# A change to a kernel

A Trainium2 kernel in raw Bass. Each change is traced through the code before it is run; then its result is given, and at the end why.

## The inputs

From the reference program:

~~~python
kernel_name = 'mk_conv_attn_hybrid_d2_conv_nchw512_r4_4478a4'
~~~

The reference program's inputs, by name, type and shape:

~~~text
x: float32 [2, 128, 16, 16]
L0_conv_log_A: float32 [16]
L0_conv_dt_w: float32 [16]
L0_conv_dt_b: float32 []
L0_conv_ln_w: float32 [16, 16]
L0_conv_ln_b: float32 [16, 16]
L1_attn_w_qkv: float32 [384, 128]
L1_attn_w_out: float32 [128, 128]
L1_attn_b_out: float32 [128]
~~~

## The kernel

This version passes the check below. Parts that the changes do not touch are left out, as marked.

~~~python
import math
from contextlib import ExitStack
import concourse.bass as bass
from concourse import mybir
F32 = mybir.dt.float32
F16 = mybir.dt.float16
BF16 = mybir.dt.bfloat16
U32 = mybir.dt.uint32
I32 = mybir.dt.int32
ALU = mybir.AluOpType
ACT = mybir.ActivationFunctionType
AX_X = mybir.AxisListType.X
P = 128
B, C, HW = 2, 128, 256
D = 16
HALVES = HW // P
NT = B * HALVES
ROWS = P // D
GROUP = C // 32
HEADS, HD = 8, 16
HG = 4
NG = B * HEADS // HG
VW = 32
EPS = 1e-5
FIELD = 1 << 16
DECAY = -math.log(0.9)
LO, OUT_LO, SHL, SHR = 16, 32, 39, 40
WIN = 4
LN_EXP_SET = 6
WARM_X, WARM_Z, WARM_SCAN, WARM_PV, WARM_OUT = 9, 1, 5, 5, 7
SHIFT_UNIT = 256.0
SHIFT_PAIR = 1.4451980835487744e+17
SP_CAP = 30.0
def conv_attn_ffn(nc, x, log_A, dt_w, dt_b, ln_w, ln_b, w_qkv, w_out, b_out, out):
    with ExitStack() as ctx:
        def sb(name, shape, dt=F32):
            return ctx.enter_context(nc.sbuf_tensor(name, shape, dt))
        def sem(name):
            return ctx.enter_context(nc.semaphore(name))
        x_sb = sb("x_sb", [P, B, HW])
        wqkv_sb = sb("wqkv_sb", [P, 3, P])
        wout_sb = sb("wout_sb", [P, P])
        wout_pad = sb("wout_pad", [P, 2, HG, VW])
        params = sb("params", [5, P])
        loga_bc = sb("loga_bc", [P, D])
        dtb_bc = sb("dtb_bc", [P, 1])
        bout_bc = sb("bout_bc", [P, P])
        wT = sb("wT", [P, 3, P])
        woutT = sb("woutT", [P, 2, P])
        pcol = sb("pcol", [P, 5])
        dtw_blocks = sb("dtw_blocks", [P, ROWS])
# ... lines 52 to 57 left out
        ident = sb("ident", [P, P])
        ident16 = sb("ident16", [P, P], F16)
        group_avg = sb("group_avg", [P, P])
        row_mask = sb("row_mask", [P, ROWS])
        qmk = sb("qmk", [P, HW], F16)
        index_less_16 = sb("index_less_16", [P, D])
        iota_i = sb("iota_i", [P, D])
# ... lines 65 to 98 left out
        qT, kT = stacks[:, 0, :, :], stacks[:, 1, :, :]
# ... lines 100 to 102 left out
        probs = sb("probs", [P, B * HEADS, HALVES, HW])
        pvq = sb("pvq", [P, NG, HW // VW, VW])
        rsum = sb("rsum", [P, NG, HW // VW])
        on = sb("on", [P, NG, HW // VW, VW])
# ... lines 107 to 117 left out
        neg_fm = sb("neg_fm", [P, NT])
        above = sb("above", [P, NT, SHR + 1])
        t3 = sb("t3", [P, NT, C])
        lift = sb("lift", [P, NT])
        turn = sb("turn", [P, NT])
        active = sb("active", [P, NT])
# ... lines 124 to 130 left out
        field = sb("field", [P, NT, 2], U32)
        mask_at = sb("mask_at", [P, 2])
        hot_at = sb("hot_at", [P, 2, D])
        hot = sb("hot", [P, NT, 2, D])
        ident2 = sb("ident2", [P, P], F16)
        eq2 = sb("eq2", [P, NT, 2, VW + WIN], F16)
        warm = sb("warm", [P, 512], BF16)
        y_sb = sb("y_sb", [P, B, HW])
        ps = ctx.enter_context(nc.psum_tensor("ps", [P, 8, 512], F32))
        xhT_ps, aT_ps, y0T_ps = ps[:, 0:2, 0:HW], ps[:, 2:6:2, 0:HW], ps[:, 3:6:2, 0:HW]
        w_ps = ps[:, 6, :]
        g_ps = ps[:, 7, 0:6].rearrange("p (b k) -> p b k", k=3)
        pcol_ps = ps[:, 5, 0:5]
        xcT_ps = ps[:, 2:6:2, 0:HW]
        z_ps = [ps[:, 3, HW + D * b:HW + D * (b + 1)] for b in range(B)]
        kb_ps = ps[:, 5, HW:HW + D]
        xtT_ps = ps[:, 0:6:5, 0:HW]
        qkv_ps = ps[:, 2:6, :]
        stacks_ps = [ps[:, bank, :].bitcast(F16).rearrange("p (o a t) -> p o a t", o=2, a=2) for bank in (6, 7, 6, 6)]
        s1_ps = [ps[:, 0, :], ps[:, 1, :]]
        s2_ps = [ps[:, 2:4, :], ps[:, 4:6, :]]
        woutT_ps = ps[:, 7, 0:2 * P]
        mT_ps = ps[:, 7, 0:HW // 2].bitcast(F16)
        pv_ps = [ps[:, bank, 0:HW] for bank in (6, 6, 6, 7)]
        proj_ps = [ps[:, 0, 0:HW].rearrange("p (t c) -> p t c", c=C), ps[:, 0:2, HW:HW + C]]
        y_ps = [ps[:, 4, 0:HW].rearrange("p (t c) -> p t c", c=C), ps[:, 4:6, HW:HW + C]]
        s_x = sem("x_in")
        s_wqkv, s_wout, s_params, s_bc, s_bout = sem("wqkv_in"), sem("wout_in"), sem("params_in"), sem("bc_in"), sem("bout_in")
        s_ident, s_gavg, s_consts, s_pad = sem("ident"), sem("gavg"), sem("consts"), sem("pads")
        s_pool = sem("pool_step")
        s_dve = sem("dve_step")
        s_act = sem("act_step")
        s_gst, s_gps, s_rsin, s_rs = sem("gstats"), sem("gavg_done"), sem("rs_in"), sem("rs_ready")
        s_y0c, s_negmu, s_xcv, s_xca, s_y0 = sem("y0_coefs"), sem("negmu"), sem("xc_dve"), sem("xc_act"), sem("y0_ready")
        s_xcTp, s_xcT, s_diag, s_kb = sem("xcT_done"), [sem(f"xcT{b}_ready") for b in range(B)], sem("diag_ready"), sem("kb_done")
        s_ones, s_zr = sem("ones_ready"), sem("z_ready")
        s_xhT, s_y0T, s_pcolT, s_wTp = sem("xhT_done"), sem("y0T_done"), sem("pcolT_done"), sem("wT_done")
        s_pcol, s_dtw, s_wT, s_ela = sem("pcol_ready"), sem("dtw_ready"), sem("wT_ready"), sem("expA_ready")
        s_xnv, s_xna, s_z = sem("xn_dve"), sem("xn_act"), sem("z_done")
        s_kz = sem("key_zeros")
        s_wmean, s_wc = sem("weight_means"), sem("centred_weights")
        s_warm = sem("warm_ready")
        s_scan, s_tst = sem("scan_done"), sem("tstats_ready")
# ... lines 174 to 182 left out
        s_s1, s_max, s_mp, s_mT = sem("s1_done"), sem("max_ready"), sem("mparts_ready"), sem("mT_done")
        s_mre, s_mro = sem("even_shifts"), sem("odd_shifts")
        s_s2, s_exp, s_pv, s_oT = sem("s2_done"), sem("exp_done"), sem("pv_done"), sem("oT_ready")
        s_pvq, s_rsum, s_on = sem("pvq_ready"), sem("rsum_ready"), sem("on_ready")
        s_wpad, s_wo, s_woT = sem("wout_padded"), sem("woutT_done"), sem("woutT_ready")
        s_proj, s_t2 = sem("proj_done"), sem("t2_ready")
        s_nfm, s_eqz = sem("t3_coefs"), sem("one_hots_zeroed")
        s_above, s_hot = sem("channels_tested"), sem("hot_fields_ready")
        s_fst = sem("last_fstats")
        s_t1b, s_fmv, s_frs = sem("t1b_ready"), sem("fvar_ready"), sem("frs_ready")
# ... lines 193 to 195 left out
        def twice(v):
            return v.rearrange("p (h d) -> p h d", d=HD).unsqueeze(2).broadcast_to([P, HEADS, 2, HD])
        def tiles(b):
            return range(HALVES * b, HALVES * (b + 1))
        def group_stacks(g, e):
            b, pair = g // 2, 2 * (g % 2)
            return stacks[:].rearrange("p o (a e) t -> p o a e t", e=2)[:, :, pair:pair + 2, e, HW * b:HW * (b + 1)]
        @block.sync
        def _(sp):
            xv = x.rearrange("b c h w -> c b (h w)")
            sp.dma_start(x_sb[:], xv).then_inc(s_x, 16)
            sp.dma_start(wqkv_sb[:], w_qkv.rearrange("(k p) h -> p k h", p=P)).then_inc(s_wqkv, 16)
            sp.dma_start(wout_sb[:], w_out).then_inc(s_wout, 16)
            yv = out.rearrange("b c h w -> c b (h w)")
            for b in range(B):
                sp.wait_ge(s_y[b], (1, HALVES)[b])
                sp.dma_start(yv[:, b, :], y_sb[:, b, :]).then_inc(s_out, 16)
            sp.wait_ge(s_out, 16 * B)
        @block.gpsimd
        def _(pool):
            given = {}
            def link(*many, s=s_pool):
                for ins in many:
                    given[s] = given.get(s, 0) + 1
                    ins.then_inc(s, 1)
                pool.wait_ge(s, given[s])
# ... lines 222 to 248 left out
            pool.wait_ge(s_diag, B)
            qv, kv = (m.rearrange("p (g a e) t -> p g a e t", a=2, e=2) for m in (qT, kT))
            for e in range(2):
                free = slice(P // 2 * (1 - e), P // 2 * (2 - e))
                pool.wait_ge(s_kz, e + 1)
                if e == 0:
                    pool.wait_ge(s_xnv, HALVES)
                    pool.wait_ge(s_wmean, 1)
                    pool.tensor_tensor(wc[:], wqkv_sb[:], wmean[:].unsqueeze(2).broadcast_to([P, 3, P]), ALU.subtract)\
                        .then_inc(s_wc, 1)
                    pool.wait_ge(s_wc, 1)
                for a in range(2):
                    row = P // 2 * (1 - e) + VW * a
                    link(pool.memset(kv[row:row + 2, :, a, e, :].bitcast(F32), SHIFT_PAIR), s=s_pad)
                link(pool.memset(qT.rearrange("p (a e) t -> p a e t", e=2)[free, :, e, :].bitcast(F32), 0.0), s=s_pad)
            def second_lows(t):
                pool.wait_ge(s_lo, t + 1)
                low = parts[:, t, :, :, 3, :]
                slot = parts[:, t, 0, :, 2, :]
                both = bass.AP(slot.tensor, slot.offset, [slot.ap[0], [HEADS * 4 * HD - HD, 2], [4 * HD, HEADS], [1, HD]])
                pool.tensor_copy(both, low).then_inc(s_dup, 1)
            second_lows(0)
            second_lows(1)
            pool.wait_ge(s_trs, 2)
            for t in tiles(1):
                pool.tensor_scalar(xt[:, t, :], t1[:, t, :], tmv[:, t, 0:1], trs[:, t:t + 1],
                                   ALU.subtract, ALU.mult).then_inc(s_xt, 1)
            pool.wait_ge(s_dup, 2)
            pool.wait_ge(s_xt, 2)
            link(pool.memset(wout_pad[:], 0.0))
            pool.wait_ge(s_wout, 16)
            pool.tensor_copy(wout_pad[:].rearrange("p g j w -> p (g j) w")[:, :, 0:HD],
                             wout_sb[:].rearrange("p (h d) -> p h d", d=HD)).then_inc(s_wpad, 1)
            link(pool.memset(mparts[:].bitcast(F32), 0.0), s=s_pad)
            pool.wait_ge(s_wpad, 1)
            link(pool.iota(qmk[:], pattern=[[1, HW]], base=0, channel_multiplier=-1,
                           allow_small_or_imprecise_dtypes=True))
            link(pool.tensor_scalar(qmk[:], qmk[:], 0.0, 0.0, ALU.max, ALU.add), s=s_consts)
            link(pool.iota(iota_i[:], pattern=[[1, D]], base=0, channel_multiplier=0,
                      allow_small_or_imprecise_dtypes=True), s=s_consts)
            link(pool.iota(index_less_16[:], pattern=[[1, D]], base=-D, channel_multiplier=0,
                      allow_small_or_imprecise_dtypes=True), s=s_consts)
            for k in range(2):
                link(pool.tensor_scalar(hot_at[:, k, :], iota_i[:], float(FIELD << 4 * k), 2.0, ALU.mult, ALU.add),
                     s=s_consts)
                link(pool.memset(mask_at[:, k:k + 1], float((FIELD << 4 * k) * (D - 1) + 2)), s=s_consts)
            link(pool.memset(flip[:].bitcast(F32), 0.0), s=s_consts)
            link(pool.tensor_scalar(ident2[:], ident16[:], 2.0, 0.0, ALU.mult, ALU.add), s=s_consts)
            pool.memset(eq2[:], 0.0).then_inc(s_eqz, 1)
            second_lows(2)
            second_lows(3)
            pool.wait_ge(s_bout, 16)
            for b in range(B):
                pool.wait_ge(s_t1, b + 1)
                for t in tiles(b):
                    pool.tensor_tensor(t1b[:, t, :], t1[:, t, :], bout_bc[:], ALU.add).then_inc(s_t1b, 1)
            for g in range(NG - 1):
                pool.wait_ge(s_rsum, g + 1)
                pool.tensor_tensor(on[:, g, :, :], pvq[:, g, :, :],
                                   rsum[:, g, :].unsqueeze(2).broadcast_to([P, HW // VW, VW]), ALU.mult)\
                    .then_inc(s_on, 1)
            for b in range(B):
                ts = slice(HALVES * b, HALVES * (b + 1))
                if b == 1:
                    pool.wait_ge(s_rsum, NG)
                    pool.tensor_tensor(on[:, NG - 1, :, :], pvq[:, NG - 1, :, :],
                                       rsum[:, NG - 1, :].unsqueeze(2).broadcast_to([P, HW // VW, VW]), ALU.mult)\
                        .then_inc(s_on, 1)
                pool.wait_ge(s_frs, b + 1)
                link(pool.tensor_scalar(neg_frs[:, ts], frs[:, ts], -1.0, 0.0, ALU.mult, ALU.add),
                     pool.tensor_scalar(one_frs[:, ts], frs[:, ts], 1.0, 0.0, ALU.add, ALU.add))
                pool.tensor_tensor(neg_fm[:, ts], fmv[:, ts, 0], neg_frs[:, ts], ALU.mult).then_inc(s_nfm, 1)
                pool.wait_ge(s_above, b + 1)
                link(pool.tensor_scalar(lift[:, ts], above[:, ts, SHL], 0.5, 0.5, ALU.mult, ALU.add))
                pool.tensor_tensor(hot[:, ts, :, :], hot_at[:].unsqueeze(1).broadcast_to([P, HALVES, 2, D]),
                                   lift[:, ts].unsqueeze(2).unsqueeze(3).broadcast_to([P, HALVES, 2, D]), ALU.mult)\
                    .then_inc(s_hot, 1)
        @block.scalar
        def _(act):
            act.add_instruction(mybir.InstLoadActFuncSet(name=nc.get_next_instruction_name(),
                                                         act_func_set_id=LN_EXP_SET, ins=[], outs=[]))
            lw = ln_w.rearrange("(t a) d -> t (a d)", t=HALVES)
            lb = ln_b.rearrange("(t a) d -> t (a d)", t=HALVES)
            act.dma_start(params[0:2, :], lw).then_inc(s_params, 16)
            act.dma_start(params[2:4, :], lb).then_inc(s_params, 16)
            act.dma_start(params[4:5, :].rearrange("p (r d) -> p r d", d=D),
                          dt_w.rearrange("(a r d) -> a r d", a=1, r=1).broadcast_to([1, ROWS, D]))\
               .then_inc(s_params, 16)
            act.dma_start(loga_bc[:], log_A.rearrange("(a d) -> a d", a=1).broadcast_to([P, D])).then_inc(s_bc, 16)
            act.dma_start(dtb_bc[:], dt_b.broadcast_to([P, 1])).then_inc(s_bc, 16)
            act.dma_start(bout_bc[:], b_out.rearrange("(a d) -> a d", a=1).broadcast_to([P, P])).then_inc(s_bout, 16)
            steps = [0]
            def link(ins):
                steps[0] += 1
                ins.then_inc(s_act, 1)
                act.wait_ge(s_act, steps[0])
            act.wait_ge(s_pcolT, 1)
            act.copy(pcol[:], pcol_ps).then_inc(s_pcol, 1)
# ... lines 347 to 351 left out
            link(act.activation(rs_ln[:], rs_in[:], ACT.Ln))
            act.activation(rs[:], rs_ln[:], ACT.Exp, scale=-0.5).then_inc(s_rs, 1)
            act.wait_ge(s_bc, 32)
            act.activation(exp_loga[:], loga_bc[:], ACT.Exp).then_inc(s_ela, 1)
            def y0_part(b):
                act.wait_ge(s_y0c, 2)
                act.activation(y0[:, b, :], x_sb[:, b, :], ACT.Identity, bias=neg_ms[:, b:b + 1],
                               scale=one_s[:, b:b + 1]).then_inc(s_y0, 1)
            y0_part(0)
            act.wait_ge(s_min, 1)
            link(act.activation(sp_exp[:], sp_min[:], ACT.Exp))
            act.activation(sp_ln[:], sp_exp[:], ACT.Ln, bias=1.0).then_inc(s_spl, 1)
            act.wait_ge(s_spa, 1)
            for b in range(B):
                act.activation(decay[:, b, :, :], sp_a[:, b, :].unsqueeze(2).broadcast_to([P, D, D]),
                               ACT.Exp, scale=-1.0).then_inc(s_dec, 1)
            y0_part(1)
            act.wait_ge(s_pcol, 1)
            act.wait_ge(s_xhT, 2)
            for h in range(HALVES):
                act.activation(xn[:, HALVES + h, :], xhT_ps[:, 1, P * h:P * (h + 1)], ACT.Identity,
                               bias=pcol[:, 2 + h:3 + h], scale=pcol[:, h:h + 1]).then_inc(s_xna, 1)
            act.wait_ge(s_wTp, 1)
            act.mul(wT[:, 0, :], w_ps[:, 0:P], 1.0 / (math.sqrt(HD) * DECAY)).then_inc(s_wT, 1)
            act.copy(wT[:, 1:3, :], w_ps[:, P:3 * P].rearrange("p (k h) -> p k h", k=2)).then_inc(s_wT, 1)
            def by_channel(b):
                act.wait_ge(s_xtTp, b + 1)
                act.copy(xtT[:, HW * b:HW * (b + 1)], xtT_ps[:, b, :]).then_inc(s_xtT, 1)
            def high_parts(t):
                act.wait_ge(s_qkv, t + 1)
                if t < HALVES:
                    act.activation(parts[:, t, :, :, 0, :].rearrange("p o h d -> p (o h) d"),
                                   qkv_ps[:, t, 0:2 * P].rearrange("p (g d) -> p g d", d=HD), ACT.Identity,
                                   scale=trs[:, t:t + 1]).then_inc(s_hi0, 1)
                    return
                act.copy(parts[:, t, 0, :, 0:2, :], twice(qkv_ps[:, t, 0:P])).then_inc(s_hi, 1)
                act.copy(parts[:, t, 1, :, 0:4:2, :], twice(qkv_ps[:, t, P:2 * P])).then_inc(s_hi, 1)
            def second_highs(t):
                act.wait_ge(s_hi0, t + 1)
                slot = parts[:, t, 0, :, 1, :]
                both = bass.AP(slot.tensor, slot.offset, [slot.ap[0], [HEADS * 4 * HD + HD, 2], [4 * HD, HEADS], [1, HD]])
                act.copy(both, parts[:, t, :, :, 0, :]).then_inc(s_hi1, 1)
            by_channel(0)
            for b in range(B):
                act.wait_ge(s_tmv, 2 * b + 2)
                link(act.activation(tln[:, 2 * b:2 * b + 2], tmv[:, 2 * b:2 * b + 2, 1], ACT.Ln, bias=EPS))
                act.activation(trs[:, 2 * b:2 * b + 2], tln[:, 2 * b:2 * b + 2], ACT.Exp, scale=-0.5)\
                   .then_inc(s_trs, 1)
                if b == 0:
# ... lines 401 to 405 left out
            def v_part(t):
                act.wait_ge(s_lo, t + 1)
                if t == 0:
                    act.wait_ge(s_pad, 1)
                values = qkv_ps[:, t, 2 * P:3 * P].rearrange("p (h d) -> p h d", d=HD)
                if t < HALVES:
                    act.activation(v_aug[:, t, :, 0:HD], values, ACT.Identity, scale=trs[:, t:t + 1]).then_inc(s_v, 1)
                else:
                    act.copy(v_aug[:, t, :, 0:HD], values).then_inc(s_v, 1)
            def even_stacks(g):
                act.wait_ge(s_stacks, g + 1)
                if g == 0:
                    for a in range(2):
                        act.copy(group_stacks(g, 0)[0:P // 2, :, a, :], stacks_ps[g][0:P // 2, :, a, :])\
                           .then_inc(s_even0, 1)
                    return
                act.copy(group_stacks(g, 0)[0:P // 2], stacks_ps[g][0:P // 2]).then_inc(s_even, 1)
            def even_shifts(g):
                act.wait_ge(s_mT, g + 1)
                act.copy(qT.rearrange("p (a e) t -> p a e t", e=2)[P // 2:P, 2 * (g % 2):2 * (g % 2) + 2, 0,
                                                                      HW * (g // 2):HW * (g // 2 + 1)],
                         mT_ps[P // 2:P, :].unsqueeze(1).broadcast_to([P // 2, 2, HW])).then_inc(s_mre, 1)
            def token_scale(b):
                act.wait_ge(s_fmv, 2 * b + 2)
                link(act.activation(fln[:, 2 * b:2 * b + 2], fmv[:, 2 * b:2 * b + 2, 1], ACT.Ln, bias=EPS))
                act.activation(frs[:, 2 * b:2 * b + 2], fln[:, 2 * b:2 * b + 2], ACT.Exp, scale=-0.5)\
                   .then_inc(s_frs, 1)
            def plus_normalised(b):
                act.wait_ge(s_nfm, b + 1)
                for t in tiles(b):
                    act.activation(t3[:, t, :], t2[:, t, :], ACT.Identity, bias=neg_fm[:, t:t + 1],
                                   scale=one_frs[:, t:t + 1]).then_inc(s_t3, 1)
            def exponentials(c):
                act.wait_ge(s_s2, c + 1)
                act.activation(probs[:, 2 * c:2 * c + 2, :, :].rearrange("p h k q -> p (h k q)"),
                               s2_ps[c % 2].rearrange("p a n -> p (a n)"), ACT.Exp, scale=DECAY)\
                   .then_inc(s_exp, 1)
            even_stacks(0)
            by_channel(1)
            even_stacks(1)
            high_parts(2)
            v_part(0)
            v_part(1)
            high_parts(3)
            act.wait_ge(s_wo, 1)
            act.copy(woutT[:].rearrange("p g c -> p (g c)"), woutT_ps).then_inc(s_woT, 1)
            v_part(2)
            v_part(3)
            even_shifts(0)
            even_stacks(2)
            exponentials(0)
            even_stacks(3)
            exponentials(1)
            for g in range(1, NG):
                even_shifts(g)
                if g == NG - 1:
                    token_scale(0)
                exponentials(2 * g)
                exponentials(2 * g + 1)
            plus_normalised(0)
            token_scale(1)
            act.wait_ge(s_yT, HALVES)
            act.copy(y_sb[:, 0, :].rearrange("p (t c) -> p t c", c=P), y_ps[0]).then_inc(s_y[0], 1)
            plus_normalised(1)
            act.wait_ge(s_yT, HALVES + 1)
            act.copy(y_sb[:, 1, 0:P], y_ps[1][:, 0, :]).then_inc(s_y[1], 1)
        @block.vector
        def _(dve):
            steps = [0]
            def link(*many):
                for ins in many:
                    steps[0] += 1
                    ins.then_inc(s_dve, 1)
                dve.wait_ge(s_dve, steps[0])
            dve.memset(warm[:], 0.0).then_inc(s_warm, 1)
            for e in range(2):
                free = slice(P // 2 * (1 - e), P // 2 * (2 - e))
                dve.memset(kT.rearrange("p (a e) t -> p a e t", e=2)[free, :, e, :], 0.0).then_inc(s_kz, 1)
            dve.memset(ones[:], 1.0).then_inc(s_ones, 1)
            dve.wait_ge(s_x, 16)
            link(*[dve.bn_stats(cst[:, b, :], x_sb[:, b, :]) for b in range(B)])
            link(*[dve.bn_aggr(cmv[:, b, 0:2], cst[:, b, :]) for b in range(B)])
            dve.tensor_scalar(negmu[:], cmv[:, :, 0], -1.0, None, ALU.mult).then_inc(s_negmu, 1)
            for b in range(B):
                dve.scalar_tensor_tensor(cmv[:, b, 2:3], cmv[:, b, 0:1], cmv[:, b, 0:1], cmv[:, b, 1:2],
                                         ALU.mult, ALU.add).then_inc(s_gst, 1)
            dve.tensor_scalar(xc[:, 0, :], x_sb[:, 0, :], cmv[:, 0, 0:1], None, ALU.subtract).then_inc(s_xcv, 1)
            dve.wait_ge(s_gps, 1)
            link(dve.tensor_copy(gmv[:], g_ps))
            link(*[dve.scalar_tensor_tensor(negvar[:, b:b + 1], gmv[:, b, 0:1], gmv[:, b, 0:1], gmv[:, b, 2:3],
                                            ALU.mult, ALU.subtract) for b in range(B)])
            link(dve.tensor_scalar(rs_in[:, 0, :], negvar[:], -1.0, EPS, ALU.mult, ALU.add))
            dve.scalar_tensor_tensor(rs_in[:, 1, :], rs_in[:, 0, :], EPS, cmv[:, :, 1], ALU.mult, ALU.add)\
               .then_inc(s_rsin, 1)
            dve.wait_ge(s_xcTp, 2)
            dve.tensor_copy(xcT[:, 1, :], xcT_ps[:, 1, :]).then_inc(s_xcT[1], 1)
            dve.wait_ge(s_rs, 1)
            dve.tensor_scalar(one_s[:], rs[:, 0, :], 1.0, None, ALU.add).then_inc(s_y0c, 1)
            dve.scalar_tensor_tensor(neg_ms[:], gmv[:, :, 0], -1.0, rs[:, 0, :], ALU.mult, ALU.mult)\
               .then_inc(s_y0c, 1)
# ... lines 506 to 517 left out
            def norm_channels(h):
                dve.wait_ge(s_pcol, 1)
                dve.wait_ge(s_xhT, 1)
                dve.tensor_scalar(xn[:, h, :], xhT_ps[:, 0, P * h:P * (h + 1)], pcol[:, h:h + 1], pcol[:, 2 + h:3 + h],
                                  ALU.mult, ALU.add).then_inc(s_xnv, 1)
            norm_channels(0)
            dve.wait_ge(s_spl, 1)
# ... lines 525 to 529 left out
            def scan(b):
                dve.wait_ge(s_aT, b + 1)
                dve.wait_ge(s_xna if b else s_xnv, 2)
                for t in tiles(b):
                    dve.tensor_tensor_scan(hs[:, t, :], aT_ps[:, b, P * (t % 2):P * (t % 2 + 1)], xn[:, t, :], 0.0,
                                           ALU.mult, ALU.add).then_inc(s_scan, 1)
            def add_y0(b):
                dve.wait_ge(s_y0T, b + 1)
                dve.wait_ge(s_scan, 2 * b + 2)
                dve.tensor_tensor(t1[:, 2 * b:2 * b + 2, :], y0T_ps[:, b, :].rearrange("p (t c) -> p t c", c=C),
                                  hs[:, 2 * b:2 * b + 2, :], ALU.add).then_inc(s_t1, 1)
                dve.wait_ge(s_t1, b + 1)
                for t in tiles(b):
                    dve.bn_stats(tst[:, t, :], t1[:, t, :]).then_inc(s_tst, 1)
            def aggregate(b):
                for t in tiles(b):
                    dve.wait_ge(s_tst, t + 1)
                    dve.bn_aggr(tmv[:, t, :], tst[:, t, :]).then_inc(s_tmv, 1)
# ... lines 548 to 567 left out
            def odd_stacks(g):
                dve.wait_ge(s_stacks, g + 1)
                if g == 0:
                    for a in range(2):
                        dve.tensor_copy(group_stacks(g, 1)[P // 2:P, :, a, :], stacks_ps[g][P // 2:P, :, a, :])\
                           .then_inc(s_odd0, 1)
                    return
                dve.tensor_copy(group_stacks(g, 1)[P // 2:P], stacks_ps[g][P // 2:P]).then_inc(s_odd, 1)
            def odd_shifts(g):
                dve.wait_ge(s_mT, g + 1)
                dve.tensor_copy(qT.rearrange("p (a e) t -> p a e t", e=2)[0:P // 2, 2 * (g % 2):2 * (g % 2) + 2, 1,
                                                                             HW * (g // 2):HW * (g // 2 + 1)],
                                mT_ps[0:P // 2, :].unsqueeze(1).broadcast_to([P // 2, 2, HW])).then_inc(s_mro, 1)
            def by_query(g):
                dve.wait_ge(s_pv, g + 1)
                dve.transpose(pvq[:, g, :, :].rearrange("p a w -> p (a w)"), pv_ps[g]).then_inc(s_pvq, 1)
            def invert(g):
                dve.wait_ge(s_pvq, g + 1)
                dve.reciprocal(rsum[:, g, :], pvq[:, g, :, HD]).then_inc(s_rsum, 1)
            def by_dim(g):
                dve.wait_ge(s_on, g + 1)
                dve.transpose(oT[:, g, :], on[:, g, :, :].rearrange("p a w -> p (a w)")).then_inc(s_oT, 1)
            def residual(b):
                if b == 1:
                    for t in tiles(1):
                        dve.wait_ge(s_proj, t)
                        dve.wait_ge(s_t1b, t + 1)
                        dve.tensor_tensor(t2[:, t, :], proj_ps[1][:, t - HALVES, :], t1b[:, t, :], ALU.add)\
                           .then_inc(s_t2, 1)
                        dve.wait_ge(s_t2, t)
                        dve.bn_stats(fst[:, t, :], t2[:, t, :]).then_inc(s_fst, 1)
                    return
                dve.wait_ge(s_proj, b + 1)
                dve.wait_ge(s_t1b, 2 * b + 2)
                dve.tensor_tensor(t2[:, 2 * b:2 * b + 2, :], proj_ps[b],
                                  t1b[:, 2 * b:2 * b + 2, :], ALU.add).then_inc(s_t2, 1)
            def token_stats(b):
                dve.wait_ge(s_t2, b + 1)
                if b == 0:
                    link(*[dve.bn_stats(fst[:, t, :], t2[:, t, :]) for t in tiles(b)])
                for t in tiles(b):
                    if b == 1:
                        dve.wait_ge(s_fst, t - 1)
                    dve.bn_aggr(fmv[:, t, :], fst[:, t, :]).then_inc(s_fmv, 1)
            def find_channels(b):
                ts = slice(HALVES * b, HALVES * (b + 1))
                dve.wait_ge(s_fmv, 2 * b + 2)
                link(dve.tensor_tensor(centred[:, ts, :], t2[:, ts, 0:SHR + 1],
                                       fmv[:, ts, 0].unsqueeze(2).broadcast_to([P, HALVES, SHR + 1]), ALU.subtract),
                     dve.tensor_scalar(bar[:, ts], fmv[:, ts, 1], EPS, 0.25, ALU.add, ALU.mult))
                link(dve.scalar_tensor_tensor(raised[:, ts, :], centred[:, ts, :], 0.0, centred[:, ts, :],
                                              ALU.max, ALU.mult))
                dve.tensor_tensor(above[:, ts, :], raised[:, ts, :],
                                  bar[:, ts].unsqueeze(2).broadcast_to([P, HALVES, SHR + 1]), ALU.is_gt)\
                   .then_inc(s_above, 1)
                dve.wait_ge(s_above, b + 1)
                one = above[:, ts, LO:LO + D]
                windows = bass.AP(one.tensor, one.offset, [one.ap[0], one.ap[1], [WIN, 3], [1, D]])
                link(dve.tensor_tensor(cand[:, ts, :, :], windows,
                                       index_less_16[:].unsqueeze(1).unsqueeze(1).broadcast_to([P, HALVES, 3, D]),
                                       ALU.mult),
                     dve.tensor_scalar(flip[:, ts, 2], above[:, ts, SHL], 15.0, None, ALU.add),
                     dve.scalar_tensor_tensor(turn[:, ts], above[:, ts, SHR], 0.5, above[:, ts, SHL], ALU.mult, ALU.max))
                link(dve.tensor_reduce(first[:, ts, :], cand[:, ts, :, :], AX_X, ALU.min),
                     dve.tensor_tensor(active[:, ts], turn[:, ts], above[:, ts, 0], ALU.mult))
            def look_up(b):
                ts = slice(HALVES * b, HALVES * (b + 1))
                link(dve.scalar_tensor_tensor(idx[:, ts, :], first[:, ts, :].bitcast(U32), 15, flip[:, ts, :],
                                              ALU.bitwise_and, ALU.bitwise_xor),
                     dve.tensor_tensor(mask[:, ts, :], mask_at[:].unsqueeze(1).broadcast_to([P, HALVES, 2]),
                                       active[:, ts].unsqueeze(2).broadcast_to([P, HALVES, 2]), ALU.mult))
                link(dve.scalar_tensor_tensor(val[:, ts], idx[:, ts, 1], 16.0, idx[:, ts, 0], ALU.mult, ALU.add))
                link(dve.tensor_tensor(shifted[:, ts], val[:, ts], idx[:, ts, 2], ALU.logical_shift_left))
            def one_hots(b):
                ts = slice(HALVES * b, HALVES * (b + 1))
                link(dve.scalar_tensor_tensor(field[:, ts, :], shifted[:, ts].unsqueeze(2).broadcast_to([P, HALVES, 2]), 3,
                                              mask[:, ts, :], ALU.bitwise_or, ALU.bitwise_and))
                dve.wait_ge(s_eqz, 1)
                dve.wait_ge(s_hot, b + 1)
                dve.tensor_tensor(eq2[:, ts, :, 0:D], hot[:, ts, :, :],
                                  field[:, ts, :].unsqueeze(3).broadcast_to([P, HALVES, 2, D]), ALU.is_equal)\
                   .then_inc(s_eq2, 1)
            def largest(h):
# ... lines 651 to 653 left out
                dve.tensor_reduce(negmax[:, g, :, quadrant], s1_ps[h % 2].rearrange("p (q k) -> p q k", q=HALVES),
                                  AX_X, ALU.max, negate=True).then_inc(s_max, 1)
                if h % HG == HG - 1:
                    dve.wait_ge(s_max, h + 1)
# ... lines 658 to 678 left out
            largest(7)
            odd_stacks(3)
            largest(8)
            odd_shifts(1)
            largest(9)
            by_query(0)
            largest(10)
            invert(0)
            largest(11)
            largest(12)
            by_dim(0)
            odd_shifts(2)
            largest(13)
            by_query(1)
            invert(1)
            largest(14)
            by_dim(1)
            largest(15)
            residual(0)
            odd_shifts(3)
            token_stats(0)
            by_query(2)
            invert(2)
            dve.wait_ge(s_consts, 9)
            find_channels(0)
            by_dim(2)
            look_up(0)
            by_query(3)
            invert(3)
            by_dim(3)
            one_hots(0)
            residual(1)
            token_stats(1)
            find_channels(1)
            look_up(1)
            one_hots(1)
            dve.wait_ge(s_yT, NT)
            dve.tensor_copy(y_sb[:, 1, P:HW], y_ps[1][:, 1, :]).then_inc(s_y[1], 1)
        @block.tensor
        def _(pe):
            def keep_warm(n, bank=0):
                for _ in range(n):
                    pe.matmul(ps[:, bank, :], warm[:, 0:P], warm[:], start=True, stop=True)
            pe.wait_ge(s_warm, 1)
            keep_warm(WARM_X)
            pe.wait_ge(s_ident, 1)
            pe.wait_ge(s_params, 48)
            pe.transpose(pcol_ps, params[:], ident[0:5, 0:5]).then_inc(s_pcolT, 1)
            pe.wait_ge(s_gavg, 2)
            pe.wait_ge(s_gst, B)
            pe.matmul(g_ps, group_avg[:], cmv[:], start=True, stop=True).then_inc(s_gps, 1)
            for b, s_xc in enumerate((s_xcv, s_xca)):
                pe.wait_ge(s_xc, 1)
# ... lines 732 to 737 left out
            pe.matmul(kb_ps, ones[:], wdb[:, HALVES:2 * HALVES, :].rearrange("p h r -> p (h r)"),
                      start=True, stop=True).then_inc(s_kb, 1)
            for b in range(B):
                pe.wait_ge(s_xcT[b], 1)
                for h in range(HALVES):
                    last = pe.matmul(z_ps[b][:, ROWS * h:ROWS * (h + 1)], xcT[:, b, P * h:P * (h + 1)], wdb[:, h, :],
                                     start=True, stop=True)
                last.then_inc(s_z, 1)
            for b in range(B):
# ... lines 747 to 751 left out
            def y0_by_token(b):
                pe.wait_ge(s_zr, B)
                pe.wait_ge(s_pcol, 1)
                pe.wait_ge(s_y0, b + 1)
                for h in range(HALVES):
                    last = pe.transpose(y0T_ps[:, b, P * h:P * (h + 1)], y0[:, b, P * h:P * (h + 1)],
                                        ident[:])
                last.then_inc(s_y0T, 1)
            def decays_by_token(b):
                pe.wait_ge(s_dec, b + 1)
                for h in range(HALVES):
                    last = pe.transpose(aT_ps[:, b, P * h:P * (h + 1)],
                                        decay[:, b, ROWS * h:ROWS * (h + 1), :].rearrange("p r c -> p (r c)"), ident[:])
                last.then_inc(s_aT, 1)
# ... lines 766 to 776 left out
            def by_channel(b):
                if b == 0:
                    pe.wait_ge(s_t1, 1)
                for t in tiles(b):
                    if b == 1:
                        pe.wait_ge(s_xt, t % 2 + 1)
                    last = pe.transpose(xtT_ps[:, b, P * (t % 2):P * (t % 2 + 1)], (t1, xt)[b][:, t, :], ident[:])
                last.then_inc(s_xtTp, 1)
            def qkv(t):
                b = t // HALVES
                pe.wait_ge(s_wT, 2)
                pe.wait_ge(s_t1, b + 1)
                pe.wait_ge(s_xtT, b + 1)
                pe.matmul(qkv_ps[:, t, 0:3 * P], xtT[:, P * t:P * (t + 1)],
                          wT[:, 0:3, :].rearrange("p k h -> p (k h)"), start=True, stop=True).then_inc(s_qkv, 1)
            by_channel(0)
            keep_warm(2, 7)
            qkv(0)
            qkv(1)
            keep_warm(WARM_SCAN, 7)
            pe.wait_ge(s_consts, 1)
            def transpose_stacks(g):
                b = g // 2
                pe.wait_ge(s_dup, HALVES * (b + 1))
                pe.wait_ge(s_hi1, HALVES)
                if g >= 2:
                    pe.wait_ge(s_even0 if g == 2 else s_even, 2)
                    pe.wait_ge(s_odd0 if g == 2 else s_odd, 2)
                for o in range(2):
                    for a in range(2):
# ... lines 807 to 812 left out
            def transpose_wout():
                pe.wait_ge(s_wpad, 1)
                pe.wait_ge(s_even, 1)
                pe.wait_ge(s_odd, 1)
                for g in range(2):
                    last = pe.transpose(woutT_ps[:, P * g:P * (g + 1)],
                                        wout_pad[:, g, :, :].rearrange("p j w -> p (j w)"), ident[:])
                last.then_inc(s_wo, 1)
            def scores_by_query(h):
                b, e = h // HEADS, h % HEADS
                if h < HG:
                    pe.wait_ge(s_even0, h // 2 + 1)
                    pe.wait_ge(s_odd0, h // 2 + 1)
                else:
                    pe.wait_ge(s_even, h // HG)
                    pe.wait_ge(s_odd, h // HG)
                if h == 0:
                    pe.wait_ge(s_pad, 7)
                if h >= 2:
                    pe.wait_ge(s_max, h - 1)
                for t in range(HALVES):
                    last = pe.matmul(s1_ps[h % 2][:, HW * t:HW * (t + 1)],
                                     qT[:, e, HW * b + P * t:HW * b + P * (t + 1)],
                                     kT[:, e, HW * b:HW * (b + 1)], start=True, stop=True)
                last.then_inc(s_s1, 1)
            def shift_rows(g):
                pe.wait_ge(s_mp, g + 1)
                if g == 0:
                    pe.wait_ge(s_woT, 1)
                else:
                    pe.wait_ge(s_mre, g)
                    pe.wait_ge(s_mro, g)
                for t in range(HALVES):
                    last = pe.transpose(mT_ps[:, P * t:P * (t + 1)],
                                        mparts[:, g, t, :, :].rearrange("p h w -> p (h w)"), ident16[:])
                last.then_inc(s_mT, 1)
            def scores_by_key(h):
                c, b, e = h // 2, h // HEADS, h % HEADS
                pe.wait_ge(s_mre if h % 2 == 0 else s_mro, h // HG + 1)
                if h % 2 == 0:
                    if c >= 2:
                        pe.wait_ge(s_exp, c - 1)
                    else:
                        pe.wait_ge(s_lo, HALVES * (c + 1))
                        pe.wait_ge(s_v, HALVES * (c + 1))
                        pe.wait_ge(s_consts, 2)
                for t in range(HALVES):
                    dst = s2_ps[c % 2][:, h % 2, HW * t:HW * (t + 1)]
                    pe.matmul(dst, kT[:, e, HW * b + P * t:HW * b + P * (t + 1)], qT[:, e, HW * b:HW * (b + 1)],
                              start=True, stop=False)
                    last = pe.matmul(dst[:, P * t:HW], ident16[:], qmk[:, 0:HW - P * t], start=False, stop=True)
                if h % 2 == 1:
                    last.then_inc(s_s2, 1)
            def values(g, t):
                b = g // 2
                if g == NG - 1:
                    pe.wait_ge(s_mre, NG)
                    pe.wait_ge(s_mro, NG)
                elif g > 0:
                    pe.wait_ge(s_pvq, g)
                else:
                    pe.wait_ge(s_odd, NG - 1)
                    pe.wait_ge(s_even, NG - 1)
                pe.wait_ge(s_exp, 2 * g + 2)
                for j in range(HG):
                    last = pe.matmul(pv_ps[g][VW * j:VW * (j + 1), :],
                                     v_aug[:, 2 * b + t, HG * (g % 2) + j, :], probs[:, HG * g + j, t, :],
                                     start=(t == 0), stop=(t == HALVES - 1))
                if t == HALVES - 1:
                    last.then_inc(s_pv, 1)
            def project(b, groups=range(2)):
                if b == 0:
                    pe.wait_ge(s_max, B * HEADS - 1)
                    steps = [(t, g) for t in range(HALVES) for g in groups]
                else:
                    pe.wait_ge(s_max, B * HEADS)
                    pe.wait_ge(s_t2, 1)
                    steps = [(t, g) for g in groups for t in range(HALVES)]
                for t, g in steps:
                    pe.wait_ge(s_oT, 2 * b + g + 1)
                    last = pe.matmul(proj_ps[b][:, t, :], oT[:, 2 * b + g, P * t:P * (t + 1)], woutT[:, g, :],
                                     start=(g == 0), stop=(g == 1), skip_group_check=True)
                    if b == 1 and g == 1:
                        last.then_inc(s_proj, 1)
                if b == 0:
                    last.then_inc(s_proj, 1)
            def output(b):
                if b == 0:
                    pe.wait_ge(s_exp, B * HEADS // 2)
                else:
                    pe.wait_ge(s_y[0], 1)
                def plain(t):
                    pe.wait_ge(s_t3, 2 * b + t + 1)
                    pe.matmul(y_ps[b][:, t, :], t3[:, 2 * b + t, :], ident[:], start=True, stop=False,
                              skip_group_check=True)
                def marked(t):
                    pe.wait_ge(s_consts, 10)
                    pe.wait_ge(s_eq2, b + 1)
                    flat = eq2[:, 2 * b + t, :, :].rearrange("p k w -> p (k w)")
                    for k in range(2):
                        last = pe.matmul(y_ps[b][OUT_LO:OUT_LO + VW, t, :], flat[:, VW * k:VW * (k + 1)], ident2[:],
                                         start=False, stop=(k == 1), skip_group_check=True)
                    last.then_inc(s_yT, 1)
                if b == 0:
                    for t in range(HALVES):
                        plain(t)
                        marked(t)
                else:
                    for t in range(HALVES):
                        plain(t)
                    for t in range(HALVES):
                        marked(t)
# ... lines 925 to 937 left out
            transpose_stacks(2)
            scores_by_key(0)
            scores_by_key(1)
            scores_by_query(6)
            scores_by_key(2)
            transpose_stacks(3)
            scores_by_query(7)
            scores_by_key(3)
            for g in range(2, NG):
                scores_by_query(HG * g)
                shift_rows(g - 1)
                scores_by_query(HG * g + 1)
                values(g - 2, 0)
                values(g - 2, 1)
                scores_by_query(HG * g + 2)
                scores_by_key(HG * g - 4)
                scores_by_key(HG * g - 3)
                scores_by_query(HG * g + 3)
                scores_by_key(HG * g - 2)
                scores_by_key(HG * g - 1)
            project(0)
            shift_rows(3)
            values(2, 0)
            values(2, 1)
            for h in range(HG * (NG - 1), HG * NG):
                scores_by_key(h)
            values(3, 0)
            values(3, 1)
            project(1, [0])
            keep_warm(WARM_PV, 2)
            project(1, [1])
            output(0)
            keep_warm(WARM_OUT, 2)
            output(1)
_INS = ["x", "L0_conv_log_A", "L0_conv_dt_w", "L0_conv_dt_b", "L0_conv_ln_w", "L0_conv_ln_b",
        "L1_attn_w_qkv", "L1_attn_w_out", "L1_attn_b_out"]
_OUTS = [((2, 128, 16, 16), "float32")]
def kernel(**inputs):
    import numpy as _np
    import concourse.bacc as _bacc
    from concourse import mybir as _mybir
    from concourse.bass_utils import run_bass_kernel_spmd as _run
    nc = _bacc.Bacc("TRN2", target_bir_lowering=False, num_devices=1)
    arrays, args = {}, []
    for name in _INS:
        a = _np.ascontiguousarray(inputs[name])
        if a.ndim == 0:
            a = a.reshape(1, 1)
        arrays[f"in_{name}_dram"] = a
        args.append(nc.dram_tensor(f"in_{name}_dram", a.shape, _mybir.dt.from_np(a.dtype), kind="ExternalInput").ap())
    for i, (shape, dtype) in enumerate(_OUTS):
        dt = _mybir.dt.from_np(_np.dtype(dtype))
        args.append(nc.dram_tensor(f"out_{i}_dram", shape, dt, kind="ExternalOutput").ap())
# ... lines 991 to 994 left out
~~~

## The check

Each version is built for the chip and then run in the instruction-level simulator with its race detector on. The run must end, and the outputs must be finite and agree with the reference within bounds. A version can fail by a data race, a semaphore race, a deadlock, NaN or inf, wrong values, a read of memory that it has not written, or a refusal by the build. The simulator fills memory that was never written with NaN and refuses most reads of bytes that still belong to an earlier tile.

## Change 1, to the kernel above

~~~diff
--- before.py
+++ after.py
@@ -27,7 +27,7 @@
 LO, OUT_LO, SHL, SHR = 16, 32, 39, 40
 WIN = 4
 LN_EXP_SET = 6
-WARM_X, WARM_Z, WARM_SCAN, WARM_PV, WARM_OUT = 9, 1, 5, 5, 7
+WARM_X, WARM_Z, WARM_SCAN, WARM_PV, WARM_OUT = 9, 1, 5, 3, 7
 SHIFT_UNIT = 256.0
 SHIFT_PAIR = 1.4451980835487744e+17
 SP_CAP = 30.0
@@ -149,6 +149,7 @@
         stacks_ps = [ps[:, bank, :].bitcast(F16).rearrange("p (o a t) -> p o a t", o=2, a=2) for bank in (6, 7, 6, 6)]
         s1_ps = [ps[:, 0, :], ps[:, 1, :]]
         s2_ps = [ps[:, 2:4, :], ps[:, 4:6, :]]
+        last_s2_ps = [ps[:, 2:4, :].rearrange("p k (a q) -> p (k a) q", q=HW), ps[:, 4:6, :].rearrange("p k (a q) -> p (k a) q", q=HW)]
         woutT_ps = ps[:, 7, 0:2 * P]
         mT_ps = ps[:, 7, 0:HW // 2].bitcast(F16)
         pv_ps = [ps[:, bank, 0:HW] for bank in (6, 6, 6, 7)]
@@ -288,6 +289,8 @@
                       allow_small_or_imprecise_dtypes=True), s=s_consts)
             link(pool.iota(index_less_16[:], pattern=[[1, D]], base=-D, channel_multiplier=0,
                       allow_small_or_imprecise_dtypes=True), s=s_consts)
+            second_lows(2)
+            second_lows(3)
             for k in range(2):
                 link(pool.tensor_scalar(hot_at[:, k, :], iota_i[:], float(FIELD << 4 * k), 2.0, ALU.mult, ALU.add),
                      s=s_consts)
@@ -295,34 +298,33 @@
             link(pool.memset(flip[:].bitcast(F32), 0.0), s=s_consts)
             link(pool.tensor_scalar(ident2[:], ident16[:], 2.0, 0.0, ALU.mult, ALU.add), s=s_consts)
             pool.memset(eq2[:], 0.0).then_inc(s_eqz, 1)
-            second_lows(2)
-            second_lows(3)
             pool.wait_ge(s_bout, 16)
             for b in range(B):
                 pool.wait_ge(s_t1, b + 1)
                 for t in tiles(b):
                     pool.tensor_tensor(t1b[:, t, :], t1[:, t, :], bout_bc[:], ALU.add).then_inc(s_t1b, 1)
-            for g in range(NG - 1):
+            def hot_fields(b):
+                ts = slice(HALVES * b, HALVES * (b + 1))
+                pool.wait_ge(s_above, b + 1)
+                link(pool.tensor_scalar(lift[:, ts], above[:, ts, SHL], 0.5, 0.5, ALU.mult, ALU.add))
+                pool.tensor_tensor(hot[:, ts, :, :], hot_at[:].unsqueeze(1).broadcast_to([P, HALVES, 2, D]),
+                                   lift[:, ts].unsqueeze(2).unsqueeze(3).broadcast_to([P, HALVES, 2, D]), ALU.mult)\
+                    .then_inc(s_hot, 1)
+            for g in range(NG):
+                if g == NG - 2:
+                    hot_fields(0)
                 pool.wait_ge(s_rsum, g + 1)
                 pool.tensor_tensor(on[:, g, :, :], pvq[:, g, :, :],
                                    rsum[:, g, :].unsqueeze(2).broadcast_to([P, HW // VW, VW]), ALU.mult)\
                     .then_inc(s_on, 1)
             for b in range(B):
                 ts = slice(HALVES * b, HALVES * (b + 1))
-                if b == 1:
-                    pool.wait_ge(s_rsum, NG)
-                    pool.tensor_tensor(on[:, NG - 1, :, :], pvq[:, NG - 1, :, :],
-                                       rsum[:, NG - 1, :].unsqueeze(2).broadcast_to([P, HW // VW, VW]), ALU.mult)\
-                        .then_inc(s_on, 1)
                 pool.wait_ge(s_frs, b + 1)
                 link(pool.tensor_scalar(neg_frs[:, ts], frs[:, ts], -1.0, 0.0, ALU.mult, ALU.add),
                      pool.tensor_scalar(one_frs[:, ts], frs[:, ts], 1.0, 0.0, ALU.add, ALU.add))
                 pool.tensor_tensor(neg_fm[:, ts], fmv[:, ts, 0], neg_frs[:, ts], ALU.mult).then_inc(s_nfm, 1)
-                pool.wait_ge(s_above, b + 1)
-                link(pool.tensor_scalar(lift[:, ts], above[:, ts, SHL], 0.5, 0.5, ALU.mult, ALU.add))
-                pool.tensor_tensor(hot[:, ts, :, :], hot_at[:].unsqueeze(1).broadcast_to([P, HALVES, 2, D]),
-                                   lift[:, ts].unsqueeze(2).unsqueeze(3).broadcast_to([P, HALVES, 2, D]), ALU.mult)\
-                    .then_inc(s_hot, 1)
+                if b == 1:
+                    hot_fields(b)
         @block.scalar
         def _(act):
             act.add_instruction(mybir.InstLoadActFuncSet(name=nc.get_next_instruction_name(),
@@ -435,6 +437,10 @@
                 for t in tiles(b):
                     act.activation(t3[:, t, :], t2[:, t, :], ACT.Identity, bias=neg_fm[:, t:t + 1],
                                    scale=one_frs[:, t:t + 1]).then_inc(s_t3, 1)
+            def last_exponentials(t):
+                act.wait_ge(s_s2, 2 * NG - 1 + t)
+                act.activation(probs[:, HG * (NG - 1):HG * NG, t, :], last_s2_ps[t],
+                               ACT.Exp, scale=DECAY).then_inc(s_exp, 1)
             def exponentials(c):
                 act.wait_ge(s_s2, c + 1)
                 act.activation(probs[:, 2 * c:2 * c + 2, :, :].rearrange("p h k q -> p (h k q)"),
@@ -456,12 +462,14 @@
             exponentials(0)
             even_stacks(3)
             exponentials(1)
-            for g in range(1, NG):
+            for g in range(1, NG - 1):
                 even_shifts(g)
-                if g == NG - 1:
-                    token_scale(0)
                 exponentials(2 * g)
                 exponentials(2 * g + 1)
+            even_shifts(NG - 1)
+            last_exponentials(0)
+            last_exponentials(1)
+            token_scale(0)
             plus_normalised(0)
             token_scale(1)
             act.wait_ge(s_yT, HALVES)
@@ -697,14 +705,14 @@
             residual(0)
             odd_shifts(3)
             token_stats(0)
+            dve.wait_ge(s_consts, 9)
+            find_channels(0)
             by_query(2)
             invert(2)
-            dve.wait_ge(s_consts, 9)
-            find_channels(0)
+            by_query(3)
+            invert(3)
             by_dim(2)
             look_up(0)
-            by_query(3)
-            invert(3)
             by_dim(3)
             one_hots(0)
             residual(1)
@@ -863,6 +871,19 @@
                     last = pe.matmul(dst[:, P * t:HW], ident16[:], qmk[:, 0:HW - P * t], start=False, stop=True)
                 if h % 2 == 1:
                     last.then_inc(s_s2, 1)
+            def last_scores_by_key():
+                b = B - 1
+                pe.wait_ge(s_mre, NG)
+                pe.wait_ge(s_mro, NG)
+                for t in range(HALVES):
+                    pe.wait_ge(s_exp, 2 * NG - 3 + t)
+                    for a in range(HG):
+                        e = HEADS - HG + a
+                        dst = last_s2_ps[t][:, a, :]
+                        pe.matmul(dst, kT[:, e, HW * b + P * t:HW * b + P * (t + 1)], qT[:, e, HW * b:HW * (b + 1)],
+                                  start=True, stop=False)
+                        last = pe.matmul(dst[:, P * t:HW], ident16[:], qmk[:, 0:HW - P * t], start=False, stop=True)
+                    last.then_inc(s_s2, 1)
             def values(g, t):
                 b = g // 2
                 if g == NG - 1:
@@ -873,7 +894,7 @@
                 else:
                     pe.wait_ge(s_odd, NG - 1)
                     pe.wait_ge(s_even, NG - 1)
-                pe.wait_ge(s_exp, 2 * g + 2)
+                pe.wait_ge(s_exp, 2 * g + 2 if g < NG - 1 else 2 * g + 1 + t)
                 for j in range(HG):
                     last = pe.matmul(pv_ps[g][VW * j:VW * (j + 1), :],
                                      v_aug[:, 2 * b + t, HG * (g % 2) + j, :], probs[:, HG * g + j, t, :],
@@ -958,13 +979,12 @@
             project(0)
             shift_rows(3)
             values(2, 0)
+            last_scores_by_key()
             values(2, 1)
-            for h in range(HG * (NG - 1), HG * NG):
-                scores_by_key(h)
             values(3, 0)
             values(3, 1)
+            keep_warm(WARM_PV, 2)
             project(1, [0])
-            keep_warm(WARM_PV, 2)
             project(1, [1])
             output(0)
             keep_warm(WARM_OUT, 2)
~~~

### Trace

1. Hunks in order.
- `WARM_PV` 5 to 3: fewer warm matmuls into bank 2.
- New `last_s2_ps`: banks 2:4 and 4:6 viewed as [P, 4, 256].
- GpSimd: `second_lows(2)`, `(3)` move ahead of the `hot_at` loop (`s_lo`, `s_dup`, `s_consts`).
- GpSimd: new `hot_fields`; all four `on` products in one loop; `hot_fields(0)` before g=2 (`s_above`, `s_hot`, `s_rsum`, `s_on`, `s_frs`).
- ScalarE: `last_exponentials(t)` reads `last_s2_ps[t]`, writes `probs[:, 12:16, t, :]` (`s_s2`, `s_exp`); `token_scale(0)` moves after them.
- VectorE: `find_channels(0)` earlier; `by_query(3)`, `invert(3)` before `by_dim(2)`.
- TensorE: `last_scores_by_key` replaces `scores_by_key(12..15)`; new `s_exp` count in `values(3, t)`; `keep_warm(WARM_PV, 2)` before `project(1, [0])`.

2. The new view. With NG = 4, index `(k a)` puts a=0,1 in the first bank (columns 0:256, 256:512) and a=2,3 in the second. Each `dst` is 256 fp32 inside one bank. Heads are e = 4..7 of b = 1, global heads 12..15, matching `probs[:, 12:16, t, :]`, shape [P,4,256] against [P,4,256]. A PSUM read and SBUF write on ScalarE are legal. Does `start=True` for a=1 spoil a=0 in the same bank? The Trainium skill, PSUM — Partial Sum Buffer, states that such a matmul clears bits, not data, and that matmuls complete in program order. The mask matmul of a=0 precedes the start of a=1, so each group is closed first. At t=1 the mask lands on `dst[:, 128:256]` from `qmk[:, 0:128]`, bits set by the matmul just before.

3. Counts on `s_s2` and `s_exp`. `scores_by_key(0..11)` give `s_s2` 6; the new function gives 7 and 8. `last_exponentials(t)` waits 7+t. `exponentials(0..5)` give `s_exp` 6, the last pair 7 and 8. Each semaphore has one incrementing engine, so the counts are unambiguous.
- t=0 overwrites banks 2,3, last read by `exponentials(4)`, increment 5: `2*NG-3+0` = 5.
- t=1 overwrites banks 4,5, read by `exponentials(5)`, increment 6: wait 6.
- `values(3,0)` waits 7, reads `probs[:, 12+j, 0, :]`, written by increment 7; `values(3,1)` waits 8.
- `output(0)` waits 8 before writing bank 4.
All four counts match their producers.

4. Removed waits. `scores_by_key(12..15)` carried `s_mre`/`s_mro` >= 4 and `s_exp` >= 5, 6. The new function has `pe.wait_ge(s_mre, NG)`, `pe.wait_ge(s_mro, NG)` and the same `s_exp` values, so none is lost.

5. Open group in bank 6. `values(2,0)` starts `pv_ps[2]` in bank 6, then the new matmuls start in banks 2 to 5 only, then `values(2,1)` accumulates. The bits of bank 6 stay set. `by_query(2)` reads it after `s_pv` >= 3.

6. Bank 7. `values(3,0)` writes bank 7 behind `s_mre`, `s_mro` >= 4, so both readers of `mT_ps` are done. `by_query(3)` reads bank 7 after `s_pv` >= 4 while TensorE moves on to banks 2, 0, 1.

7. Moved `keep_warm(3, 2)`. Does it overwrite bank 2 under `last_exponentials(0)`? It follows `values(3,1)`, whose wait `s_exp` >= 8 covers both last exponentials. Nothing printed reads bank 2 later.

8. Cycle search, TensorE tail. `shift_rows(3)` needs `s_mp` 4 from `largest(15)`, whose increment line is left out; its place in the VectorE order is unchanged. `last_scores_by_key` needs `odd_shifts(3)`, which follows `residual(0)`, needing `s_proj` 1 from `project(0)`, issued earlier, and `s_t1b` 2. `even_shifts(3)` follows `exponentials(5)`, needing `s_s2` 6, issued before `project(0)`. `values(2,0)` needs `s_pvq` 2 from `by_query(1)`. `values(3,*)` has no `s_pvq` wait, so `s_pv` reaches 4 without VectorE going beyond `odd_shifts(3)`.

9. VectorE and GpSimd tail. `find_channels(0)` needs `s_fmv` 2 (its own `token_stats(0)`) and `s_consts` 9; it raises `s_above` to 1. GpSimd runs `on` g=0, g=1, then `hot_fields(0)` waits `s_above` 1. `by_dim(0)`, `by_dim(1)` need only `s_on` 1, 2, given before that wait. Then `invert(2)`, `invert(3)` give `s_rsum` 3, 4, GpSimd gives `s_on` 3, 4, and `by_dim(2)`, `by_dim(3)` give `s_oT` 3, 4 for `project(1, …)`. `one_hots(0)` finds `s_hot` 1. `residual(1)` needs `s_proj` 2, 3 from `project(1, [1])`, which precedes `output(0)`. ScalarE `token_scale(0)` gives `s_frs` 1, GpSimd `s_nfm` 1, `plus_normalised(0)` `s_t3` 2, so `output(0)` runs. For b=1: `s_fmv` 4, `s_frs` 2, `s_nfm` 2, `s_above` 2, `s_hot` 2. The chain has no back edge.

10. Moved `second_lows(2)`, `(3)`. They wait `s_lo` 3, 4 with only four printed links on `s_consts` issued ahead. `shift_rows` and `scores_by_key(0)` need `s_woT` and `s_consts` 2; the `qmk` link precedes the moved calls. Printed links number 1+1+1+4+1+1 = 9, yet `marked` waits 10, so one increment sits in left-out lines before `qmk` (`pe.wait_ge(s_consts, 1)` then `qmk` as 2). Total 10: `flip` is 9, `ident2` is 10. Their order is unchanged. `low_parts` is left out; the only printed VectorE wait on `s_consts` comes long after `transpose_stacks(3)`. `s_dup` keeps order 3, 4.

11. Data in `hot_fields(0)`. It reads `above[:, 0:2, SHL]` behind `s_above` 1, `lift` behind its `link`, and `hot_at` behind the `s_consts` links. Does the removed `s_frs` wait ahead of it matter? It reads nothing from `frs`. `hot[:, 0:2]` is read behind `s_hot` 1. The `s_pool` counter follows trace order, and each `link` waits for its full count.

12. `neg_fm[:, 0:2]` reads `fmv` behind `s_frs` 1, which follows `s_fmv` 2; `neg_frs` is behind the `link`. Both orderings are explicit.

13. `look_up(0)` reads `first` and `active`, written under the final `link` of `find_channels(0)`, which waits on `s_dve`; `flip[:, ts, 2]` is written after `s_consts` 9, moved along with the call. `on[:, 3]` reads `pvq[:, 3]` behind `s_rsum` 4, which follows `s_pvq` 4.

14. Banks 4,5 against other readers. `qkv_ps` and `y0T_ps` readers finished before earlier `scores_by_key` writes there; the t=1 write meets only `exponentials(5)`, closed in step 3.

15. Weighing. No wait is lost, no cycle forms, heads and key halves map as before, and accumulation bits hold. The riskiest new access is the t=1 write into banks 4,5 followed by the early `values(3,0)` read of `probs` while `last_exponentials(1)` writes the other half: `pe.wait_ge(s_exp, 2 * NG - 3 + t)` closes the first, and the `t=0` and `t=1` slices of `probs` are disjoint for the second. The residual risk lies in left-out lines. The version is expected to pass.

Verdict before the run: it passes the check (chance of passing: 88 in 100).

### Result

The version passed the check. It also gave the right result on a Trainium2 chip.

## Why change 1 passed

A near version failed with a data race:

~~~text
PsumBankConflict: PSUM bank conflict (core 0): Activation READ(ps) and the earlier PE WRITE(ps) both use PSUM bank 2, partitions 0-31, and nothing orders them: the earlier instruction is PE instruction #208 and engine Activation is only synchronized with PE instructions through #206.
Prior Instruction I-942 :  PE Matmult out=[dt.float32@ps_set+1408:[[4096, 128], [1, 128]]] in=[dt.float16@qmk_set:[[256, 128], [1, 128]], dt.float16@ident16_set:[[128, 128], [1, 128]]] start_tensor_calc=False stop_tensor_calc=True tile_size=(128, 128) tile_position=(0, 0) 
[cut]
~~~

From that version to this one:

~~~diff
--- before.py
+++ after.py
@@ -150,5 +150,5 @@
         s1_ps = [ps[:, 0, :], ps[:, 1, :]]
         s2_ps = [ps[:, 2:4, :], ps[:, 4:6, :]]
-        last_s2_ps = ps[:, 2:6, :]
+        last_s2_ps = [ps[:, 2:4, :].rearrange("p k (a q) -> p (k a) q", q=HW), ps[:, 4:6, :].rearrange("p k (a q) -> p (k a) q", q=HW)]
         woutT_ps = ps[:, 7, 0:2 * P]
         mT_ps = ps[:, 7, 0:HW // 2].bitcast(F16)
@@ -440,5 +440,5 @@
             def last_exponentials(t):
                 act.wait_ge(s_s2, 2 * NG - 1 + t)
-                act.activation(probs[:, HG * (NG - 1):HG * NG, t, :], last_s2_ps[:, :, HW * t:HW * (t + 1)],
+                act.activation(probs[:, HG * (NG - 1):HG * NG, t, :], last_s2_ps[t],
                                ACT.Exp, scale=DECAY).then_inc(s_exp, 1)
             def exponentials(c):
@@ -876,9 +876,9 @@
                 pe.wait_ge(s_mre, NG)
                 pe.wait_ge(s_mro, NG)
-                pe.wait_ge(s_exp, B * HEADS // 2 - 2)
                 for t in range(HALVES):
+                    pe.wait_ge(s_exp, 2 * NG - 3 + t)
                     for a in range(HG):
                         e = HEADS - HG + a
-                        dst = last_s2_ps[:, a, HW * t:HW * (t + 1)]
+                        dst = last_s2_ps[t][:, a, :]
                         pe.matmul(dst, kT[:, e, HW * b + P * t:HW * b + P * (t + 1)], qT[:, e, HW * b:HW * (b + 1)],
                                   start=True, stop=False)
~~~

The weak point is the overlap of ScalarE and TensorE in the last group. `last_exponentials(0)` waits only for `s_s2` 7, so it can read PSUM while TensorE already writes the `t=1` scores; nothing orders the two. The Trainium skill, PSUM — Partial Sum Buffer, gives the rule: two engines on one bank and quadrant collide even at different columns. The new view satisfies it: `last_s2_ps[0]` lies in banks 2,3 and `last_s2_ps[1]` in banks 4,5. `pe.wait_ge(s_exp, 2 * NG - 3 + t)` gives 5 and 6 and holds each write behind `exponentials(4)` and `exponentials(5)`.

The near version had `last_s2_ps = ps[:, 2:6, :]` and `dst = last_s2_ps[:, a, HW * t:HW * (t + 1)]`: one bank per head, both halves in it. I-942 writes at offset 1408 = 2·512 + 256 + 128, 128 columns from `qmk`: the mask matmul of `t=1`, `a=0` in bank 2. It is PE #208; ScalarE was synchronized through #206, which fits the last `t=0` matmul. The message names the reader only as an Activation read of bank 2. The code fixes it as `last_exponentials(0)` on columns 0:256 of that bank: `exponentials(4)` is ordered ahead of these writes by the `s_exp` wait, and `last_exponentials(1)` waits for `s_s2` 8, which follows all `t=1` matmuls. Message and skill agree. No chip result is shown for that version.

The trace in hindsight. The forecast was right. Steps 2 and 3 decided it by placing `t=0` in banks 2,3 and `t=1` in banks 4,5. No step tested the `t=1` writes against the concurrent `last_exponentials(0)` read; step 15 credits the `s_exp` wait, which orders those writes only behind `exponentials(5)`, while the bank split closes that pair.

Step 10 is false in "only four printed links on `s_consts` issued ahead": three are printed (the `qmk` `tensor_scalar`, `iota_i`, `index_less_16`); the `qmk` iota links on `s_pool`.

Step 8 (`s_mp` from `largest(15)`) and step 10 (tenth `s_consts` increment, `low_parts`) rested on left-out lines; the pass settles that neither hides a deadlock or race.

To carry over. When a ScalarE or VectorE read of PSUM is released after only part of a matmul sequence, list the banks it reads and the banks that the remaining matmuls write with nothing ordering them behind that read; they must differ by bank or quadrant, since different columns are not enough.
